# A change to a kernel

A Trainium2 kernel in Tile for eight cores. Each change is traced through the code before it is run; then its result is given, and at the end why.

## The inputs

From the reference program:

~~~python
kernel_name = 'mk_adaln_d1_jaxref_r4_eddf33'
~~~

The reference program's inputs, by name, type and shape, before any split over the cores:

~~~text
L0_attn_x: bfloat16 [16, 1024, 256]
L0_attn_q_w: bfloat16 [256, 256]
L0_attn_q_b: bfloat16 [256]
L0_attn_k_w: bfloat16 [256, 256]
L0_attn_k_b: bfloat16 [256]
L0_attn_v_w: bfloat16 [256, 256]
L0_attn_v_b: bfloat16 [256]
L0_attn_o_w: bfloat16 [256, 256]
L0_attn_o_b: bfloat16 [256]
L0_ffn_w_gate: bfloat16 [704, 256]
L0_ffn_w_up: bfloat16 [704, 256]
L0_ffn_w_down: bfloat16 [256, 704]
L0_c: bfloat16 [16, 256]
L0_wmod: bfloat16 [256, 1536]
~~~

## The kernel

This version passes the check below. Parts that the changes do not touch are left out, as marked.

~~~python
import numpy as np
import concourse.bass as bass
import concourse.tile as tile
from concourse import mybir
from contextlib import ExitStack
F32 = mybir.dt.float32
BF = mybir.dt.bfloat16
F16 = mybir.dt.float16
I32 = mybir.dt.int32
I16 = mybir.dt.int16
ACT = mybir.ActivationFunctionType
OP = mybir.AluOpType
X = mybir.AxisListType.X
D, H, HD, S, I = 256, 16, 16, 1024, 704
CR = 63
def input_shard_spec():
    ax = ("core_a", "core_b", "hbm")
    return {
        "L0_attn_x": (ax, None, None),
        "L0_c": (ax, None),
        "L0_ffn_w_gate": (ax, None),
        "L0_ffn_w_up": (ax, None),
        "L0_ffn_w_down": (ax, None),
    }
def _consts(nc):
# ... lines 26 to 28 left out
    hi = ali.astype(np.float16)
    lo = (ali - hi.astype(np.float32)).astype(np.float16)
# ... lines 31 to 41 left out
    B = -60000.0
    msk = np.stack([np.where(f > p, B, 0.0), np.where(f > p + 64, B, 0.0),
                    np.where(p > f, B, 0.0), np.where(p + 64 > f, B, 0.0)], 1)
    msk = np.concatenate([msk, msk], 0).astype(np.float16)
    i64 = np.concatenate([np.eye(64), np.eye(64)], 0).astype(np.float16)
# ... lines 47 to 49 left out
    c["msk"] = nc.inline_tensor(msk, name="c_msk")
    c["i64"] = nc.inline_tensor(i64, name="c_i64")
# ... lines 52 to 56 left out
    def __init__(self):
        self.t = {"PE": 0.0, "ACT": 0.0, "DVE": 0.0, "POOL": 0.0}
        self.ready = {}
        self.cur = "main"
    def add(self, eng, cost, lat):
        t0 = max(self.t[eng], self.ready.get(self.cur, 0.0))
        self.t[eng] = t0 + cost
        self.ready[self.cur] = t0 + cost + lat
def _n(ap):
    n = 1
    for d in ap.shape[1:]:
        n *= d
    return n
class _Eng:
    def __init__(self, eng, plan, key):
        self._e, self._p, self._k = eng, plan, key
    def __getattr__(self, name):
# ... lines 74 to 77 left out
        def call(*a, **kw):
# ... lines 79 to 86 left out
            elif k == "DVE":
# ... lines 88 to 95 left out
                elif out.dtype == F16:
                    c = n * 0.0007 + 0.06
                else:
                    c = n * 0.00104 + 0.07
                p.add(k, c, 0.08)
            else:
                c = n * 0.0011 + 0.25 if name == "tensor_scalar" else n * 0.0021 + 0.1
                p.add(k, c, 0.15)
            return f(*a, **kw)
        return call
def kernel(tc, ins, outs):
    nc = tc.nc
    plan = _Plan()
    V, G, A, PE = (_Eng(e, plan, k) for e, k in ((nc.vector, "DVE"), (nc.gpsimd, "POOL"), (nc.scalar, "ACT"), (nc.tensor, "PE")))
    SP = nc.sync
# ... lines 111 to 113 left out
    with ExitStack() as es:
        cp = es.enter_context(tc.sbuf_pool(name="const", bufs=1))
        bp = es.enter_context(tc.sbuf_pool(name="batch", bufs=2))
        wp = es.enter_context(tc.sbuf_pool(name="work", bufs=2))
        pp = es.enter_context(tc.sbuf_pool(name="pexp", bufs=6))
        stp = es.enter_context(tc.psum_pool(name="st", bufs=3))
        op = es.enter_context(tc.psum_pool(name="acc", bufs=1))
        xp = es.enter_context(tc.psum_pool(name="mxp", bufs=1))
        mp = es.enter_context(tc.psum_pool(name="misc", bufs=2))
        def ps(shape, dt=F32):
            return mp.tile(shape, dt, name="mps", tag="mps")
        cs = cp.tile([2, D], BF, name="cs")
        SP.dma_start(cs[:], c_in[:, :])
        xs = []
        for b in range(2):
            xt = cp.tile([128, 8, D], BF, name=f"xt{b}")
            xs.append(xt)
        def load_x(b, q):
            SP.dma_start(xs[b][:, 4 * q:4 * q + 4, :], x_in[b, 512 * q:512 * q + 512, :].rearrange("(t p) f -> p t f", p=128))
        load_x(0, 0)
        wm = cp.tile([128, 2, 6 * D], BF, name="wm")
        A.dma_start(wm[:], ins["L0_wmod"].rearrange("(k p) f -> p k f", p=128))
        id32 = cp.tile([128, 128], F32, name="id32")
        id16 = cp.tile([128, 128], F16, name="id16")
        nid16 = cp.tile([128, 128], F16, name="nid16")
        msk = cp.tile([128, 4, 128], F16, name="msk")
        i64 = cp.tile([128, 64], F16, name="i64")
        A.dma_start(id32[:], consts["id32"][:, :])
        SP.dma_start(id16[:], consts["id16"][:, :])
        wns = {}
        for nm in ("k", "q", "v", "o"):
            wn = wp.tile([128, 2, D], BF, name="wn", bufs=2)
            (A if nm in "qk" else SP).dma_start(wn[:], ins[f"L0_attn_{nm}_w"].rearrange("(k p) f -> p k f", p=128))
            wns[nm] = wn
        bcol = cp.tile([128, 3, 2], BF, name="bcol")
        for i, nm in enumerate(("q", "k", "v")):
            SP.dma_start(bcol[:, i, :], ins[f"L0_attn_{nm}_b"].rearrange("(k p) -> p k", p=128))
        SP.dma_start(nid16[:], consts["nid16"][:, :])
        SP.dma_start(msk[:], consts["msk"][:, :, :])
        SP.dma_start(i64[:], consts["i64"][:, :])
        idb = cp.tile([128, 128], BF, name="idb")
        V.tensor_copy(idb[:], id16[:])
        zero = cp.tile([128, 136], F16, name="zero")
        V.memset(zero[:], 0.0)
        QA, KA, VA = {}, {}, {}
        def alloc_attn(b, c):
            qa = bp.tile([128, 8, 512], F16, name="QA", bufs=2)
            ka = bp.tile([128, 8, 512], F16, name="KA", bufs=3)
            va = bp.tile([128, 4, H, HD + 1], F16, name="VA", bufs=4)
            for j in range(2):
                SP.dma_start(qa[64 * j + 48:64 * j + 64, :, :], consts["qaug"][j, :, :, :])
                SP.dma_start(ka[64 * j + 48:64 * j + 64, :, :], consts["kaug"][c, j, :, :, :])
            G.memset(va[:, :, :, HD:HD + 1], 1.0)
            QA[b, c], KA[b, c], VA[b, c] = qa, ka, va
        ct = cp.tile([2, D], F32, name="ct")
        A.activation(ct[:], cs[:], ACT.Tanh, scale=0.5)
        V.scalar_tensor_tensor(ct[:], ct[:], 1.0, cs[:], op0=OP.add, op1=OP.mult)
        c2 = ct
        V.tensor_scalar(c2[:], ct[:], 128.0, None, op0=OP.mult)
        sT = cp.tile([128, 2, 2], F32, name="sT")
        p0 = ps([128, 2, 2])
        for k in range(2):
            PE.transpose(p0[:, k, :], c2[:, 128 * k:128 * k + 128], id32[0:2, 0:2])
        V.tensor_copy(sT[:], p0[:])
        sH = cp.tile([128, 2, 2], F16, name="sH")
        sL = cp.tile([128, 2, 2], F16, name="sL")
        V.tensor_copy(sH[:], sT[:])
        V.tensor_sub(sL[:], sT[:], sH[:])
        modT = cp.tile([128, 4, 2], F32, name="modT")
# ... lines 183 to 190 left out
        ones = cp.tile([128, 128], F16, name="ones")
        V.memset(ones[:], 1.0)
        wT = {}
        def load_wT(nm):
            t = cp.tile([128, 2, D], BF, name=f"w{nm}T")
            p0 = ps([128, 2, D], BF)
            for k in range(2):
                for m in range(2):
                    PE.transpose(p0[:, k, 128 * m:128 * m + 128], wns[nm][:, m, 128 * k:128 * k + 128], idb[:])
            if nm == "q":
                A.activation(t[:], p0[:], ACT.Copy, scale=0.25)
            else:
                A.activation(t[:], p0[:], ACT.Copy)
            wT[nm] = t
        for nm in ("k", "q", "v"):
            load_wT(nm)
        bc32 = cp.tile([128, 3, 2], F32, name="bc32")
        V.tensor_copy(bc32[:], bcol[:])
        V.tensor_scalar(bc32[:, 0, :], bcol[:, 0, :], 0.25, None, op0=OP.mult)
        def ln_acc(mv, tiles, a, e):
            for i in range(a, e):
                st6 = wp.tile([128, 6], F32, name="st6", bufs=4)
                V.bn_stats(st6[:], tiles[i])
                V.bn_aggr(mv[:, i, :], st6[:])
        def ln_fin(mv, nt):
            v = wp.tile([128, 4], F32, name="lnv")
            y = wp.tile([128, 4], F32, name="lny")
            a = wp.tile([128, 4], F32, name="lna")
            nb = wp.tile([128, 4], F32, name="lnb")
            V.tensor_scalar(v[:, :nt], mv[:, :nt, 1], 1e-5, None, op0=OP.add)
            V.tensor_scalar(y[:, :nt].bitcast(I32), v[:, :nt].bitcast(I32), 1, None, op0=OP.logical_shift_right)
            V.tensor_scalar(y[:, :nt].bitcast(I32), y[:, :nt].bitcast(I32), -1.0, float(0x5F3759DF), op0=OP.mult, op1=OP.add)
            for _ in range(3):
# ... lines 224 to 226 left out
            V.scalar_tensor_tensor(nb[:, :nt], mv[:, :nt, 0], -1.0, y[:, :nt], op0=OP.mult, op1=OP.mult)
            return y, nb
        qk_ready = set()
        used = [0]
        pend1, pend2 = [], []
        freed = []
        def acq(k=0):
            while True:
                for t in [t for t in freed if t <= plan.t["PE"]]:
                    freed.remove(t)
                    used[0] -= 1
                if used[0] < (1 if pend1 else 2):
                    break
                yield
            used[0] += 1
        def rel(k=0):
            freed.append(plan.ready[plan.cur])
        def qkv(b, hf):
            sc = nc.dram_tensor(f"sc{b}{hf}", [2, 2, 256, 512], F16)
            tl = [xs[b][:, 4 * hf + t, :] for t in range(4)]
            mv = wp.tile([128, 4, 2], F32, name="mv", bufs=4)
            ln_acc(mv, tl, 0, 2)
# ... lines 249 to 252 left out
            hH = bp.tile([128, 2, 512], F16, name="hH")
            hL = bp.tile([128, 2, 512], F16, name="hL", bufs=1)
            nh = [wp.tile([128, 2, D], F32, name="hx", bufs=4) for _ in range(2)]
            for t in range(4):
                G.tensor_scalar(nh[t // 2][:, t % 2, :], tl[t], r[:, t:t + 1], nb[:, t:t + 1], op0=OP.mult, op1=OP.add)
            yield
            yield
            for k in range(2):
                yield from acq()
                p0 = ps([128, 512])
                for t in range(4):
                    PE.transpose(p0[:, 128 * t:128 * t + 128], nh[t // 2][:, t % 2, 128 * k:128 * k + 128], id32[:])
                yield
                h32 = wp.tile([128, 512], F32, name="h32")
                A.activation(hH[:, k, :], p0[:], ACT.Identity, bias=modT[:, k, b:b + 1], scale=modT[:, 2 + k, b:b + 1])
                A.activation(h32[:], p0[:], ACT.Identity, bias=modT[:, k, b:b + 1], scale=modT[:, 2 + k, b:b + 1])
                rel()
                G.tensor_sub(hL[:, k, :], h32[:], hH[:, k, :])
                yield
            alloc_attn(b, hf)
            for nm, dst, i in (("k", KA[b, hf], 1), ("q", QA[b, hf], 0)):
                for m in range(2):
                    hi = wp.tile([128, 512], F16, name="hi", bufs=3)
                    lo = wp.tile([128, 512], F16, name="lo", bufs=3)
                    yield from acq()
                    p0 = ps([128, 512])
                    nn = 0
                    for s_ in (hH, hL):
                        for k in range(2):
# ... lines 282 to 284 left out
                    bias = bc32[:, i, m:m + 1]
                    A.activation(hi[:], p0[:], ACT.Identity, bias=bias)
                    if (b, hf) == (0, 0):
                        V.scalar_tensor_tensor(lo[:], p0[:], bias, hi[:], op0=OP.add, op1=OP.subtract)
                    else:
                        f32 = wp.tile([128, 512], F32, name="h32")
                        A.activation(f32[:], p0[:], ACT.Identity, bias=bias)
                        G.tensor_sub(lo[:], f32[:], hi[:])
                    rel()
                    SP.dma_start(sc[i, 0, 128 * m:128 * m + 128, :], hi[:])
                    SP.dma_start(sc[i, 1, 128 * m:128 * m + 128, :], lo[:])
                    yield
                for s_, w in enumerate((0, 1, 0) if nm == "k" else (0, 0, 1)):
                    for j in range(2):
                        (A if (b, hf) == (0, 0) and j else SP).dma_start(dst[64 * j + 16 * s_:64 * j + 16 * s_ + 16, :, :],
                                     sc[i, w, :, :].rearrange("(g j d) c -> j d g c", j=2, d=16)[j])
            for t2 in range(2):
                yield from acq()
                p0 = ps([128, 2, D])
                for t in range(2):
                    for k in range(2):
                        o = 128 * (2 * t2 + t)
                        PE.matmul(p0[:, t, :], lhsT=hH[:, k, o:o + 128], rhs=wT["v"][:, k, :], start=k == 0, stop=k == 1)
                yield
                A.activation(VA[b, hf][:, 2 * t2:2 * t2 + 2, :, 0:HD], p0[:].rearrange("p t (h d) -> p t h d", d=HD), ACT.Copy)
                rel()
                yield
            qk_ready.add((b, hf))
        def max_ops(b, c, g):
            qa = QA[b, c]
            W = c + 1
            mx = wp.tile([128, 2, 4, W], F32, name=f"mx{c}", bufs=4)
            out_ = []
            def op(t, cc):
                nk = 512 if cc < c else 128 * (t + 1)
                last = cc == c
                px = xp.tile([128, 2, 512], F32, name="xps")
                for j in range(2):
                    o = 64 * j
                    PE.matmul(px[:, j, :nk], lhsT=qa[o:o + CR, g, 128 * t:128 * t + 128], rhs=KA[b, cc][o:o + CR, g, 0:nk],
                              start=True, stop=not last, tile_position=(o, 0), skip_group_check=True)
                if last:
                    for u in range(2):
                        for j in range(2):
                            o = 64 * j
                            PE.matmul(px[:, j, nk - 128 + 64 * u:nk - 64 + 64 * u], lhsT=msk[o:o + 64, 2 + u, :], rhs=i64[o:o + 64, :],
                                      start=False, stop=u == 1, tile_position=(o, 0), skip_group_check=True)
                V.tensor_reduce(mx[:, :, t, cc], px[:, :, :nk], axis=X, op=OP.max)
            def fin0():
                m16 = wp.tile([128, 8], F16, name="m16", bufs=6)
                if W == 1:
                    V.tensor_copy(m16[:], mx[:].rearrange("p j t w -> p (j t w)"))
                else:
                    V.tensor_tensor(m16[:].rearrange("p (j t) -> p j t", j=2), mx[:, :, :, 0], mx[:, :, :, 1], op=OP.max)
                return m16
            def fin1(m16):
                pT = ps([8, 128])
                PE.matmul(pT[:], lhsT=m16[:], rhs=nid16[:], start=True, stop=True)
                return pT
            def fin2(pT):
                mT = wp.tile([8, 128], F16, name="mT")
                V.tensor_copy(mT[:], pT[:])
                for j in range(2):
                    SP.dma_start(qa[64 * j + CR:64 * j + CR + 1, g, :], mT[4 * j:4 * j + 4, :])
            return [(op, t, cc) for t in range(4) for cc in range(W)], fin0, fin1, fin2
        def stage_max(b, c, gg):
            qa = QA[b, c]
            W = c + 1
            mx = wp.tile([128, 2, 2, 4, W], F32, name=f"mx{c}")
            for g2 in range(2):
                g = 2 * gg + g2
                for t in range(4):
                    for cc in range(W):
                        nk = 512 if cc < c else 128 * (t + 1)
                        for j in range(2):
                            o = 64 * j
                            p0 = xp.tile([128, 512], F32, name="xps")
                            last = cc == c
                            PE.matmul(p0[:, :nk], lhsT=qa[o:o + CR, g, 128 * t:128 * t + 128], rhs=KA[b, cc][o:o + CR, g, 0:nk],
                                      start=True, stop=not last, tile_position=(o, 0), skip_group_check=True)
                            if last:
                                for u in range(2):
                                    PE.matmul(p0[:, nk - 128 + 64 * u:nk - 64 + 64 * u], lhsT=msk[o:o + 64, 2 + u, :], rhs=i64[o:o + 64, :],
                                              start=False, stop=u == 1, tile_position=(o, 0), skip_group_check=True)
                            V.tensor_reduce(mx[:, j, g2, t, cc:cc + 1], p0[:, :nk], axis=X, op=OP.max)
            m16 = wp.tile([128, 16], F16, name="m16")
            if c == 0:
                V.tensor_copy(m16[:], mx[:].rearrange("p j g t w -> p (j g t w)"))
            else:
                V.tensor_tensor(m16[:].rearrange("p (j g t) -> p j g t", j=2, g=2), mx[:, :, :, :, 0], mx[:, :, :, :, 1], op=OP.max)
            pT = ps([16, 128])
            PE.matmul(pT[:], lhsT=m16[:], rhs=nid16[:], start=True, stop=True)
            mT = wp.tile([16, 128], F16, name="mT")
            V.tensor_copy(mT[:], pT[:])
            for j in range(2):
                SP.dma_start(qa[64 * j + CR:64 * j + CR + 1, 2 * gg:2 * gg + 2, :], mT[8 * j:8 * j + 8, :])
        Os, Ps, Abs = {}, {}, {}
        def qk_exp(b, c, g, kt):
            qa = QA[b, c]
            q0 = max(0, 128 * kt - 512 * c)
            n = 512 - q0
            ka = KA[b, kt // 4]
            kc = 128 * (kt % 4)
            sts = [stp.tile([128, 512], F32, name="sps") for j in range(2)]
            for j in range(2):
                o = 64 * j
                PE.matmul(sts[j][:, :n], lhsT=ka[o:o + 64, g, kc:kc + 128], rhs=qa[o:o + 64, g, q0:512],
                          start=True, stop=kt < 4 * c, tile_position=(o, 0), skip_group_check=True)
            if kt >= 4 * c:
                for u in range(2):
                    for j in range(2):
                        o = 64 * j
                        PE.matmul(sts[j][:, 64 * u:64 * u + 64], lhsT=msk[o:o + 64, u, :], rhs=i64[o:o + 64, :], start=False,
                                  stop=u == 1, tile_position=(o, 0), skip_group_check=True)
            pj = []
            for j in range(2):
                P = pp.tile([128, 512], BF, name="P")
                A.activation(P[:, :n], sts[j][:, :n], ACT.Exp)
                pj.append(P)
            Ps[b, c, g, kt] = pj
        def pv(b, c, g, kt):
            q0 = max(0, 128 * kt - 512 * c)
            if kt == 0:
                O = op.tile([128, 4, 2, HD + 1], F32, name="O")
                Os[b, c, g] = O
                PE.matmul(O[:].rearrange("p a b c -> p (a b c)"), lhsT=zero[:, 0:128], rhs=zero[:, 0:136], start=True, stop=False, skip_group_check=True)
            O = Os[b, c, g]
            pj = Ps.pop((b, c, g, kt))
            for j in range(2):
                for qt in range(q0 // 128, 4):
                    off = 128 * qt - q0
                    PE.matmul(O[:, qt, j, :], lhsT=pj[j][:, off:off + 128], rhs=VA[b, kt // 4][:, kt % 4, 2 * g + j, :],
                              start=False, stop=kt == 4 * c + qt, skip_group_check=True)
            if kt == 4 * c + 3:
                Ab = Abs[b, c]
                R = wp.tile([128, 4, 2], F32, name="R")
                V.reciprocal(R[:], O[:, :, :, HD])
                V.tensor_tensor(Ab[:, :, 32 * g:32 * g + 32].rearrange("p t (j d) -> p t j d", j=2), O[:, :, :, 0:HD],
                                R[:].unsqueeze(3).broadcast_to([128, 4, 2, HD]), op=OP.mult)
        C22 = float(2 ** 22)
        def quant32(src, dst, P, nb):
            mx = wp.tile([128, 32], F32, name="qmx", bufs=4)
            rs = wp.tile([128, 32], F32, name="qrs", bufs=4)
            V.tensor_reduce(mx[:P, :nb], src, axis=X, op=OP.max, apply_absolute_value=True)
            yield
            V.tensor_scalar(mx[:P, :nb], mx[:P, :nb], (1.0 + 2.0 ** -22) / 6.0, 1e-12, op0=OP.mult, op1=OP.max)
            yield
            V.reciprocal(rs[:P, :nb], mx[:P, :nb])
            y = wp.tile([128, 32, 16], F32, name="qy", bufs=4)
            m = wp.tile([128, 32, 16], F32, name="qm", bufs=4)
# ... lines 435 to 437 left out
            yield
            V.tensor_scalar(m[:P, :nb].bitcast(I32), y[:P, :nb].bitcast(I32), 0x7F800000, None, op0=OP.bitwise_and)
            yield
            V.tensor_scalar(m[:P, :nb], m[:P, :nb], 1.0, 1.5 * C22, op0=OP.max, op1=OP.mult)
            G.tensor_tensor(y[:P, :nb], y[:P, :nb], m[:P, :nb], op=OP.add)
            G.tensor_tensor(q[:P, :nb], y[:P, :nb], m[:P, :nb], op=OP.subtract)
# ... lines 444 to 447 left out
        def quant16(src, dst, nb):
            mx = wp.tile([128, 44], F32, name="hmx", bufs=4)
            rs = wp.tile([128, 44], F32, name="hrs", bufs=4)
# ... lines 451 to 455 left out
            y = wp.tile([128, 44, 16], F16, name="hy", bufs=4)
            m = wp.tile([128, 44, 16], F16, name="hm", bufs=4)
# ... lines 458 to 470 left out
        NW = 2 * 88 * 2 + 6 * 32
        wall = cp.tile([128, 8, NW], F16, name="wall")
        def ffn_weights():
            wmine = cp.tile([128, NW], F16, name="wmine")
            G.memset(wmine[:], 0.0)
            for i, nm in enumerate(("gate", "up")):
                wn = wp.tile([88, D], BF, name="fwn")
                SP.dma_start(wn[:], ins[f"L0_ffn_w_{nm}"][:, :])
                wq = wp.tile([88, D], F16, name="fwq")
# ... lines 480 to 488 left out
            wn = wp.tile([32, I], BF, name="fwn2", bufs=1)
            SP.dma_start(wn[:], ins["L0_ffn_w_down"][:, :])
            wq = wp.tile([32, I], F16, name="fwq2", bufs=1)
# ... lines 492 to 496 left out
            for k in range(6):
                P = 128 if k < 5 else 64
# ... lines 499 to 516 left out
        def w_gu(i, k, q):
            return wall[:, 2 * q:2 * q + 2, 176 * i + 88 * k:176 * i + 88 * k + 88]
        rowmod, woG, boG = {}, [], []
        def rowmods():
            sHB = wp.tile([128, 2, 2, 128], F16, name="xq", bufs=4)
            sLB = wp.tile([128, 2, 2, 128], F16, name="xq", bufs=4)
            sH32 = cp.tile([128, 2, 2], F32, name="sH32")
            sL32 = cp.tile([128, 2, 2], F32, name="sL32")
# ... lines 525 to 530 left out
            for b in range(2):
                for sec, nm in ((2, "ga"), (3, "sb"), (4, "cb"), (5, "gb")):
# ... lines 533 to 540 left out
                    t = cp.tile([128, D], F32, name=f"{nm}{b}")
# ... lines 542 to 545 left out
                    else:
                        sg = wp.tile([128, D], F32, name="y0", bufs=3)
                        mg = wp.tile([128, D], F32, name="y0", bufs=3)
# ... lines 549 to 559 left out
            obr = cp.tile([1, D], BF, name="obr")
            SP.dma_start(obr[:], ins["L0_attn_o_b"][:].unsqueeze(0))
            one1 = cp.tile([1, 128], BF, name="one1")
            V.memset(one1[:], 1.0)
            bvB = cp.tile([128, 2, 128], BF, name="bvB")
# ... lines 565 to 571 left out
            for b in range(2):
                t = wp.tile([128, D], F32, name="y0", bufs=3)
                V.tensor_tensor(t[:], pbo[:], rowmod["ga", b][:], op=OP.mult)
                bh = cp.tile([1, D], F16, name=f"boH{b}")
                bl = cp.tile([1, D], F16, name=f"boL{b}")
                V.tensor_copy(bh[:], t[0:1, :])
                V.tensor_sub(bl[:], t[0:1, :], bh[:])
                hl = cp.tile([2, D], F16, name=f"boG{b}")
# ... lines 580 to 584 left out
            for b in range(2):
                hi = cp.tile([128, 2, D], F16, name=f"woH{b}")
                lo = cp.tile([128, 2, D], F16, name=f"woL{b}")
                for k in range(2):
                    w32 = wp.tile([128, D], F32, name="y0", bufs=3)
# ... lines 590 to 594 left out
        def bcn(t, n):
            return t[:].unsqueeze(1).broadcast_to([128, n, D])
        def ffn(b, c, t0, n, pa=None, bk=0):
            pa = pa or ps
            Ab = Abs[b, c]
            x1 = bp.tile([128, 2, D], F32, name="x1", bufs=4)
# ... lines 601 to 606 left out
            aT = bp.tile([128, 2, 2, 128], F16, name="aT", bufs=3)
# ... lines 608 to 624 left out
            mv = wp.tile([128, 4, 2], F32, name="mv", bufs=4)
# ... lines 626 to 628 left out
            h2 = wp.tile([128, 2, D], F32, name="hx", bufs=4)
# ... lines 630 to 636 left out
            xq = wp.tile([128, 2, D], F16, name="xq", bufs=4)
# ... lines 638 to 644 left out
            xT = bp.tile([128, 2, 2, 128], F16, name="xT", bufs=4)
# ... lines 646 to 648 left out
            ym = bp.tile([128, 2, D], BF, name="ym", bufs=4)
            yms[b, c, t0] = ym
            hhs = {}
            def gu(t):
                hh = wp.tile([128, I], F16, name="hh", bufs=4)
                hhs[t] = hh
                for q in range(4):
                    yield from acq(bk)
                    pg = pa([128, 2, 176])
                    for i in range(2):
                        for k in range(2):
                            PE.matmul(pg[:, i, :].rearrange("p (r n) -> p r n", r=2), lhsT=xT[:, t, k, :], rhs=w_gu(i, k, q), start=k == 0, stop=k == 1)
                    yield
                    th = wp.tile([128, 176], F32, name="th")
                    A.activation(th[:], pg[:, 0, :], ACT.Tanh, scale=0.5)
                    V.scalar_tensor_tensor(th[:], th[:], 1.0, pg[:, 0, :], op0=OP.add, op1=OP.mult)
                    V.tensor_tensor(hh[:, 176 * q:176 * q + 176], th[:], pg[:, 1, :], op=OP.mult)
                    rel(bk)
                    yield
            def rest(t):
                hq = hhs[t]
                yield from quant16(hhs[t][:].rearrange("p (a e) -> p a e", e=16), hq[:].rearrange("p (a e) -> p a e", e=16), 44)
                yield from acq(bk)
                pT2 = pa([128, 6, 128], F16)
                for k in range(6):
                    P = 128 if k < 5 else 64
                    PE.transpose(pT2[:P, k, :], hq[:, 128 * k:128 * k + P], id16[:])
                yield
                hT = wp.tile([128, 6, 128], F16, name="hT", bufs=4)
                A.activation(hT[:, 0:5, :], pT2[:, 0:5, :], ACT.Copy)
                A.activation(hT[:64, 5, :], pT2[:64, 5, :], ACT.Copy)
                rel(bk)
                yield
                yield from acq(bk)
                p0 = pa([128, D])
                for k in range(6):
                    P = 128 if k < 5 else 64
                    PE.matmul(p0[:].rearrange("p (r n) -> p r n", r=8), lhsT=hT[:P, k, :], rhs=wall[:P, :, 352 + 32 * k:384 + 32 * k], start=k == 0, stop=k == 5)
                yield
                y0 = wp.tile([128, D], F32, name="y0", bufs=3)
                A.activation(y0[:], p0[:], ACT.Copy, scale=0.5)
                rel(bk)
                G.tensor_tensor(y0[:], y0[:], rowmod["gb", b][:], op=OP.mult)
                G.tensor_tensor(ym[:, t, :], y0[:], x1[:, t, :], op=OP.add)
            yield from gu(0)
            if n == 1:
                yield from rest(0)
            else:
                a, e = gu(1), rest(0)
                while a or e:
                    if a and next(a, 1):
                        a = None
                    if e and next(e, 1):
                        e = None
                    yield
                yield from rest(1)
            ready.append((b, c, t0, n))
        yms, ready = {}, []
        def gathers():
            while True:
# ... lines 709 to 713 left out
                every = nc.dram_tensor(f"ev{b}{c}{t0}", [8, 128, ns * D], BF)
                stack = ExitStack()
                cc = stack.enter_context(tc.collective(replica_groups=[list(range(8))], shared_outs=[every[:, :, :]], sems=1))
                (recv,) = cc.sems
                yield
                cc.remote_dma_broadcast_einops(every[:, :, :], ym[:, :ns, :].rearrange("p t f -> p (t f)"), remote_sem=recv, repeat="R p f -> S R p f")
                for _ in range(10 if not tail[0] else 0):
                    yield
                cc.wait_inc(recv, 16, acquire=[every[:, :, :]])
# ... lines 723 to 726 left out
                yield
        tail = [False]
        def run(*gens):
            for g_ in gens:
                yield from g_
        def waitfor(cond):
            while not cond():
                yield
        def lazy(f, *a):
            yield from f(*a)
        steps = [(b, c, g, kt) for b in range(2) for c in range(2) for g in range(8) for kt in range(4 * c + 4)]
        first = {}
        for i, (b, c, g, kt) in enumerate(steps):
            if kt == 0:
                first[b, c, g] = i
        LAT = 5
        load_x(0, 1)
        plan.cur = "P"
        for _ in qkv(0, 0):
            plan.t["PE"] = max(plan.t.values()) + 0.1
        load_x(1, 0)
        load_x(1, 1)
# ... lines 749 to 753 left out
        def pull_group():
            b, c, g = groups[gi[0]]
            gi[0] += 1
            ops, fin0, fin1, fin2 = max_ops(b, c, g)
            ln, S0 = 4 * c + 4, first[b, c, g]
            for k, o in enumerate(ops):
                maxq.append([S0 - LAT - ln + (k + 1) * ln / len(ops), o, (b, c, g, fin0, fin1, fin2) if k == len(ops) - 1 else None])
        crow = {}
        def max_fin(force=False):
            if pend2 and (force or plan.ready["fin"] <= plan.t["PE"]):
                plan.cur = "fin"
                key, f, pT = pend2.pop(0)
                f(pT)
                rel()
                crow[key] = plan.ready["fin"] + 2.9
                return True
            for t in [t for t in freed if t <= plan.t["PE"]]:
                freed.remove(t)
                used[0] -= 1
            if pend1 and not pend2 and used[0] < 2 and (force or pend1[0][3] <= plan.t["PE"]):
                key, f1, f2, _, m16 = pend1.pop(0)
                plan.cur = "fin"
                plan.ready["fin"] = 0.0
                used[0] += 1
                pend2.append((key, f2, f1(m16)))
                return True
            return False
        def do_max(i, force=False):
            if not maxq:
                if gi[0] == len(groups) or groups[gi[0]][:2] not in qk_ready:
                    return False
                pull_group()
            if len(pend1) >= 3 or maxq[0][0] > i or not (force or plan.ready.get("mx", 0) <= plan.t["PE"]):
                return False
            plan.cur = "mx"
            _, (f, t, cc), fin = maxq.pop(0)
            f(t, cc)
            if fin:
                m16 = fin[3]()
                pend1.append((fin[:3], fin[4], fin[5], plan.ready["mx"], m16))
            return True
        pro = run(rowmods(), ffn_weights(), qkv(0, 1))
        plan.cur = "P"
        while do_max(-1, True):
            while max_fin(True):
                pass
            plan.cur = "P"
            plan.t["PE"] = max(plan.t.values()) + 0.1
            for _ in range(4):
                next(pro, None)
        while max_fin(True) or pend1:
            plan.t["PE"] = max(plan.t.values()) + 0.1
        plan.cur = "P"
        for _ in pro:
            plan.t["PE"] = max(plan.t.values()) + 0.1
        t0_ = max(plan.t.values())
        for k in plan.t:
            plan.t[k] = t0_
        streams = {
            "Q": run(waitfor(att(0, 0)), lazy(qkv, 1, 0), waitfor(att(0, 1)), lazy(qkv, 1, 1)),
            "A": run(waitfor(att(0, 0)), lazy(ffn, 0, 0, 0, 2), waitfor(att(0, 1)),
                     lazy(ffn, 0, 1, 0, 2), waitfor(att(1, 0)), lazy(ffn, 1, 0, 0, 2)),
            "B": run(waitfor(att(0, 0)), lazy(ffn, 0, 0, 2, 2), waitfor(att(0, 1)),
                     lazy(ffn, 0, 1, 2, 2), waitfor(att(1, 0)), lazy(ffn, 1, 0, 2, 2)),
            "G": gathers(),
        }
        def idle():
            now = plan.t["PE"]
            plan.t["PE"] = min([t for t in [*plan.ready.values(), *freed] if t > now], default=now + 0.2)
        def pump(names):
            some = False
            for nm in names:
                if nm in streams and plan.ready.get(nm, 0) <= plan.t["PE"] + 0.05:
                    plan.cur = nm
                    before = dict(plan.t)
                    if next(streams[nm], 1) is not None:
                        del streams[nm]
                    some |= before != plan.t
            return some
        with tc.manual_schedule(engines={mybir.EngineType.PE, mybir.EngineType.Activation, mybir.EngineType.DVE, mybir.EngineType.Pool}):
            prev = None
            order = ["A", "B"]
            exps = [0.0] * 3
            for i, st_ in enumerate(steps):
                b, c, g, kt = st_
                if g == 0 and kt == 0:
                    Abs[b, c] = bp.tile([128, 4, D], F16, name="Ab")
                if kt == 0:
                    while (b, c, g) not in crow:
                        if not max_fin(True) and not do_max(i + 99, True):
                            if not pump(["Q", "A", "B"]):
                                idle()
                gate = max(exps[1], crow[b, c, g] if kt == 0 else 0.0)
                while plan.t["PE"] < gate:
                    order.reverse()
                    if not (max_fin() or do_max(i + 6) or pump(["Q"] + order)):
                        break
                key = f"s{i}"
                plan.cur = key
                plan.ready[key] = gate
                qk_exp(*st_)
                exps = [exps[2], plan.t["ACT"] - 0.45, plan.t["ACT"]]
                start = plan.t["PE"]
                next(streams["G"])
                while plan.t["PE"] < start + 0.9:
                    order.reverse()
                    if not (max_fin() | do_max(i + 4) | pump(["Q"] + order)):
                        break
                if prev:
                    plan.cur = pkey
                    pv(*prev)
                    if prev[2:] == (7, 4 * prev[1] + 3):
                        done_chunks.add(prev[:2])
                prev, pkey = st_, key
            plan.cur = pkey
            pv(*prev)
            done_chunks.add((1, 1))
            tail[0] = True
            todo = [0, 1, 2, 3]
            while len(streams) > 1 or ready or todo:
                while todo and len(streams) < 5:
                    t = todo.pop(0)
                    streams[f"T{t}"] = ffn(1, 1, t, 1)
                names = [n_ for n_ in streams if n_ != "G"]
                if not pump(names):
                    idle()
                next(streams["G"])
            for k in range(3):
                next(streams["G"])
~~~

## The check

Each version is built for the chip and then run in the instruction-level simulator with its race detector on. The run must end, and the outputs must be finite and agree with the reference within bounds. A version can fail by a data race, a semaphore race, a deadlock, NaN or inf, wrong values, a read of memory that it has not written, or a refusal by the build. The simulator fills memory that was never written with NaN and refuses most reads of bytes that still belong to an earlier tile. Tile gives a tile its slot at its first write; tiles of one tag take their slots in the order in which the code first writes them, while other ready work may be reordered; a deadlock over slots is found when the kernel is built.

## Change 1, to the kernel above

~~~diff
--- before.py
+++ after.py
@@ -115,13 +115,17 @@
         cp = es.enter_context(tc.sbuf_pool(name="const", bufs=1))
         bp = es.enter_context(tc.sbuf_pool(name="batch", bufs=2))
         wp = es.enter_context(tc.sbuf_pool(name="work", bufs=2))
-        pp = es.enter_context(tc.sbuf_pool(name="pexp", bufs=6))
-        stp = es.enter_context(tc.psum_pool(name="st", bufs=3))
+        pp = es.enter_context(tc.sbuf_pool(name="pexp", bufs=3))
+        stp = es.enter_context(tc.psum_pool(name="st", bufs=2))
         op = es.enter_context(tc.psum_pool(name="acc", bufs=1))
         xp = es.enter_context(tc.psum_pool(name="mxp", bufs=1))
-        mp = es.enter_context(tc.psum_pool(name="misc", bufs=2))
+        mp = es.enter_context(tc.psum_pool(name="misc", bufs=1))
         def ps(shape, dt=F32):
             return mp.tile(shape, dt, name="mps", tag="mps")
+        def ps1(shape, dt=F32):
+            return stp.tile(shape, dt, name="sps", tag="sps")
+        def ps2(shape, dt=F32):
+            return xp.tile(shape, dt, name="xps", tag="xps")
         cs = cp.tile([2, D], BF, name="cs")
         SP.dma_start(cs[:], c_in[:, :])
         xs = []
@@ -142,7 +146,7 @@
         SP.dma_start(id16[:], consts["id16"][:, :])
         wns = {}
         for nm in ("k", "q", "v", "o"):
-            wn = wp.tile([128, 2, D], BF, name="wn", bufs=2)
+            wn = wp.tile([128, 2, D], BF, name="wn", bufs=1)
             (A if nm in "qk" else SP).dma_start(wn[:], ins[f"L0_attn_{nm}_w"].rearrange("(k p) f -> p k f", p=128))
             wns[nm] = wn
         bcol = cp.tile([128, 3, 2], BF, name="bcol")
@@ -227,21 +231,25 @@
             V.scalar_tensor_tensor(nb[:, :nt], mv[:, :nt, 0], -1.0, y[:, :nt], op0=OP.mult, op1=OP.mult)
             return y, nb
         qk_ready = set()
-        used = [0]
+        used = [0, 0, 0]
+        CAP = (1, 2, 1)
         pend1, pend2 = [], []
-        freed = []
+        freed = [[], [], []]
+        def settle(k):
+            for t in [t for t in freed[k] if t <= plan.t["PE"]]:
+                freed[k].remove(t)
+                used[k] -= 1
         def acq(k=0):
             while True:
-                for t in [t for t in freed if t <= plan.t["PE"]]:
-                    freed.remove(t)
-                    used[0] -= 1
-                if used[0] < (1 if pend1 else 2):
+                settle(k)
+                if used[k] < CAP[k] and not (k == 0 and pend1):
                     break
                 yield
-            used[0] += 1
+            used[k] += 1
         def rel(k=0):
-            freed.append(plan.ready[plan.cur])
-        def qkv(b, hf):
+            freed[k].append(plan.ready[plan.cur])
+        def qkv(b, hf, pa=None, bk=0):
+            pa = pa or ps
             sc = nc.dram_tensor(f"sc{b}{hf}", [2, 2, 256, 512], F16)
             tl = [xs[b][:, 4 * hf + t, :] for t in range(4)]
             mv = wp.tile([128, 4, 2], F32, name="mv", bufs=4)
@@ -258,24 +266,24 @@
             yield
             yield
             for k in range(2):
-                yield from acq()
-                p0 = ps([128, 512])
+                yield from acq(bk)
+                p0 = pa([128, 512])
                 for t in range(4):
                     PE.transpose(p0[:, 128 * t:128 * t + 128], nh[t // 2][:, t % 2, 128 * k:128 * k + 128], id32[:])
                 yield
                 h32 = wp.tile([128, 512], F32, name="h32")
                 A.activation(hH[:, k, :], p0[:], ACT.Identity, bias=modT[:, k, b:b + 1], scale=modT[:, 2 + k, b:b + 1])
                 A.activation(h32[:], p0[:], ACT.Identity, bias=modT[:, k, b:b + 1], scale=modT[:, 2 + k, b:b + 1])
-                rel()
+                rel(bk)
                 G.tensor_sub(hL[:, k, :], h32[:], hH[:, k, :])
                 yield
             alloc_attn(b, hf)
             for nm, dst, i in (("k", KA[b, hf], 1), ("q", QA[b, hf], 0)):
                 for m in range(2):
-                    hi = wp.tile([128, 512], F16, name="hi", bufs=3)
-                    lo = wp.tile([128, 512], F16, name="lo", bufs=3)
-                    yield from acq()
-                    p0 = ps([128, 512])
+                    hi = wp.tile([128, 512], F16, name="hi", bufs=2)
+                    lo = wp.tile([128, 512], F16, name="lo", bufs=2)
+                    yield from acq(bk)
+                    p0 = pa([128, 512])
                     nn = 0
                     for s_ in (hH, hL):
                         for k in range(2):
@@ -290,7 +298,7 @@
                         f32 = wp.tile([128, 512], F32, name="h32")
                         A.activation(f32[:], p0[:], ACT.Identity, bias=bias)
                         G.tensor_sub(lo[:], f32[:], hi[:])
-                    rel()
+                    rel(bk)
                     SP.dma_start(sc[i, 0, 128 * m:128 * m + 128, :], hi[:])
                     SP.dma_start(sc[i, 1, 128 * m:128 * m + 128, :], lo[:])
                     yield
@@ -299,15 +307,15 @@
                         (A if (b, hf) == (0, 0) and j else SP).dma_start(dst[64 * j + 16 * s_:64 * j + 16 * s_ + 16, :, :],
                                      sc[i, w, :, :].rearrange("(g j d) c -> j d g c", j=2, d=16)[j])
             for t2 in range(2):
-                yield from acq()
-                p0 = ps([128, 2, D])
+                yield from acq(bk)
+                p0 = pa([128, 2, D])
                 for t in range(2):
                     for k in range(2):
                         o = 128 * (2 * t2 + t)
                         PE.matmul(p0[:, t, :], lhsT=hH[:, k, o:o + 128], rhs=wT["v"][:, k, :], start=k == 0, stop=k == 1)
                 yield
                 A.activation(VA[b, hf][:, 2 * t2:2 * t2 + 2, :, 0:HD], p0[:].rearrange("p t (h d) -> p t h d", d=HD), ACT.Copy)
-                rel()
+                rel(bk)
                 yield
             qk_ready.add((b, hf))
         def max_ops(b, c, g):
@@ -318,7 +326,7 @@
             def op(t, cc):
                 nk = 512 if cc < c else 128 * (t + 1)
                 last = cc == c
-                px = xp.tile([128, 2, 512], F32, name="xps")
+                px = xp.tile([128, 2, 512], F32, name="xps", tag="xps")
                 for j in range(2):
                     o = 64 * j
                     PE.matmul(px[:, j, :nk], lhsT=qa[o:o + CR, g, 128 * t:128 * t + 128], rhs=KA[b, cc][o:o + CR, g, 0:nk],
@@ -385,22 +393,19 @@
             n = 512 - q0
             ka = KA[b, kt // 4]
             kc = 128 * (kt % 4)
-            sts = [stp.tile([128, 512], F32, name="sps") for j in range(2)]
+            st = stp.tile([128, 2, 512], F32, name="sps", tag="sps")
             for j in range(2):
                 o = 64 * j
-                PE.matmul(sts[j][:, :n], lhsT=ka[o:o + 64, g, kc:kc + 128], rhs=qa[o:o + 64, g, q0:512],
+                PE.matmul(st[:, j, :n], lhsT=ka[o:o + 64, g, kc:kc + 128], rhs=qa[o:o + 64, g, q0:512],
                           start=True, stop=kt < 4 * c, tile_position=(o, 0), skip_group_check=True)
             if kt >= 4 * c:
                 for u in range(2):
                     for j in range(2):
                         o = 64 * j
-                        PE.matmul(sts[j][:, 64 * u:64 * u + 64], lhsT=msk[o:o + 64, u, :], rhs=i64[o:o + 64, :], start=False,
+                        PE.matmul(st[:, j, 64 * u:64 * u + 64], lhsT=msk[o:o + 64, u, :], rhs=i64[o:o + 64, :], start=False,
                                   stop=u == 1, tile_position=(o, 0), skip_group_check=True)
-            pj = []
-            for j in range(2):
-                P = pp.tile([128, 512], BF, name="P")
-                A.activation(P[:, :n], sts[j][:, :n], ACT.Exp)
-                pj.append(P)
+            pj = pp.tile([128, 2, 512], BF, name="P")
+            A.activation(pj[:, :, :n], st[:, :, :n], ACT.Exp)
             Ps[b, c, g, kt] = pj
         def pv(b, c, g, kt):
             q0 = max(0, 128 * kt - 512 * c)
@@ -413,7 +418,7 @@
             for j in range(2):
                 for qt in range(q0 // 128, 4):
                     off = 128 * qt - q0
-                    PE.matmul(O[:, qt, j, :], lhsT=pj[j][:, off:off + 128], rhs=VA[b, kt // 4][:, kt % 4, 2 * g + j, :],
+                    PE.matmul(O[:, qt, j, :], lhsT=pj[:, j, off:off + 128], rhs=VA[b, kt // 4][:, kt % 4, 2 * g + j, :],
                               start=False, stop=kt == 4 * c + qt, skip_group_check=True)
             if kt == 4 * c + 3:
                 Ab = Abs[b, c]
@@ -674,7 +679,7 @@
                     P = 128 if k < 5 else 64
                     PE.transpose(pT2[:P, k, :], hq[:, 128 * k:128 * k + P], id16[:])
                 yield
-                hT = wp.tile([128, 6, 128], F16, name="hT", bufs=4)
+                hT = wp.tile([128, 6, 128], F16, name="hT", bufs=3)
                 A.activation(hT[:, 0:5, :], pT2[:, 0:5, :], ACT.Copy)
                 A.activation(hT[:64, 5, :], pT2[:64, 5, :], ACT.Copy)
                 rel(bk)
@@ -742,7 +747,7 @@
         LAT = 5
         load_x(0, 1)
         plan.cur = "P"
-        for _ in qkv(0, 0):
+        for _ in qkv(0, 0, ps1, 1):
             plan.t["PE"] = max(plan.t.values()) + 0.1
         load_x(1, 0)
         load_x(1, 1)
@@ -767,10 +772,8 @@
                 rel()
                 crow[key] = plan.ready["fin"] + 2.9
                 return True
-            for t in [t for t in freed if t <= plan.t["PE"]]:
-                freed.remove(t)
-                used[0] -= 1
-            if pend1 and not pend2 and used[0] < 2 and (force or pend1[0][3] <= plan.t["PE"]):
+            settle(0)
+            if pend1 and not pend2 and used[0] < 1 and (force or pend1[0][3] <= plan.t["PE"]):
                 key, f1, f2, _, m16 = pend1.pop(0)
                 plan.cur = "fin"
                 plan.ready["fin"] = 0.0
@@ -819,7 +822,7 @@
         }
         def idle():
             now = plan.t["PE"]
-            plan.t["PE"] = min([t for t in [*plan.ready.values(), *freed] if t > now], default=now + 0.2)
+            plan.t["PE"] = min([t for t in [*plan.ready.values(), *freed[0], *freed[1], *freed[2]] if t > now], default=now + 0.2)
         def pump(names):
             some = False
             for nm in names:
@@ -833,17 +836,17 @@
         with tc.manual_schedule(engines={mybir.EngineType.PE, mybir.EngineType.Activation, mybir.EngineType.DVE, mybir.EngineType.Pool}):
             prev = None
             order = ["A", "B"]
-            exps = [0.0] * 3
+            exps = [0.0] * 2
             for i, st_ in enumerate(steps):
                 b, c, g, kt = st_
                 if g == 0 and kt == 0:
-                    Abs[b, c] = bp.tile([128, 4, D], F16, name="Ab")
+                    Abs[b, c] = bp.tile([128, 4, D], F16, name="Ab", bufs=4)
                 if kt == 0:
                     while (b, c, g) not in crow:
                         if not max_fin(True) and not do_max(i + 99, True):
                             if not pump(["Q", "A", "B"]):
                                 idle()
-                gate = max(exps[1], crow[b, c, g] if kt == 0 else 0.0)
+                gate = max(exps[0], crow[b, c, g] if kt == 0 else 0.0)
                 while plan.t["PE"] < gate:
                     order.reverse()
                     if not (max_fin() or do_max(i + 6) or pump(["Q"] + order)):
@@ -852,10 +855,10 @@
                 plan.cur = key
                 plan.ready[key] = gate
                 qk_exp(*st_)
-                exps = [exps[2], plan.t["ACT"] - 0.45, plan.t["ACT"]]
+                exps = [exps[1], plan.t["ACT"] + 0.1]
                 start = plan.t["PE"]
                 next(streams["G"])
-                while plan.t["PE"] < start + 0.9:
+                while plan.t["PE"] < start + 1.2:
                     order.reverse()
                     if not (max_fin() | do_max(i + 4) | pump(["Q"] + order)):
                         break
@@ -871,9 +874,9 @@
             tail[0] = True
             todo = [0, 1, 2, 3]
             while len(streams) > 1 or ready or todo:
-                while todo and len(streams) < 5:
+                while todo and sum(2 if n_ in "AB" else 1 for n_ in streams if n_ != "G") < 4:
                     t = todo.pop(0)
-                    streams[f"T{t}"] = ffn(1, 1, t, 1)
+                    streams[f"T{t}"] = ffn(1, 1, t, 1, *((ps1, 1), (ps1, 1), (ps2, 2), (ps, 0))[t])
                 names = [n_ for n_ in streams if n_ != "G"]
                 if not pump(names):
                     idle()
~~~

### Trace

1. The hunks in order.
   - Pools: `pexp` 6→3, `st` 3→2, `misc` 2→1. New helpers `ps1` (tag `sps`) and `ps2` (tag `xps`).
   - `wn` bufs 2→1.
   - `used`, `freed` become lists per pool, with `CAP = (1, 2, 1)` and `settle`.
   - `qkv` takes `pa, bk`; `hi`/`lo` bufs 3→2.
   - `xps` gets a tag. `qk_exp` uses one `[128, 2, 512]` PSUM tile and one paired `P`; `pv` indexes `pj[:, j, ...]`.
   - `hT` bufs 4→3. `qkv(0, 0, ps1, 1)`.
   - `max_fin` uses `settle(0)` and `used[0] < 1`; `idle` lists three `freed` lists.
   - `Ab` bufs 2→4; `gate`, `exps` and 0.9→1.2 alter emission order only.
   - Tail: weighted stream count; T0 and T1 on `ps1`, T2 on `ps2`, T3 on `ps`.

2. PSUM space. `sps` is 2·512·4 = 4096 B, two banks, times 2 bufs = 4 banks. `O` is 4·2·17·4 = 544 B, one bank. `xps` is two banks. `mps` is one. The total is 4+1+2+1 = 8, exactly the eight banks. The `ps1` tiles of `qkv` are 2048 B each and sit inside the first bank of a slot, so no matmul output crosses a bank.

3. SBUF. `wn` −1024 B, `hi` and `lo` −2048 B, `hT` −1536 B, `Ab` +2·2048 B = +4096 B. `P` was 6·1024 B and is now 3·2048 B. The net is −512 B per partition, so space does not grow.

4. `qk_exp`: could the two row tiles collide in one bank? `st[:, 0, :n]` occupies bytes 0–2047 and `st[:, 1, :n]` bytes 2048–4095, hence separate banks. The Trainium skill's PSUM page makes different row tiles writing one bank a hazard; here o=0 always writes bank 0 and o=64 always bank 1, the masks included. Each `start` matmul clears only its own bank, and the mask matmul with `start=False` adds over columns 0–127 just written (n is at least 128 on a diagonal tile).

5. The Exp reads `st[:, :, :n]` across two banks. The advanced-details page states that trn2 reads several PSUM banks in one instruction. For kt=3, c=0, n=128: columns 0–127 of both halves are written and only these are read, so no NaN fill enters. `pv` reads `pj[:, j, off:off+128]` with off+128 ≤ n; at kt=3, qt=3, off=0. All these bytes come from the same Exp.

6. Slots of `sps` and `P` in the attention loop. Step 0 takes slot 0, step 1 slot 1, and step 2 needs step 0's Exp, already emitted on ACT. `pv(prev)` comes after `qk_exp` of the next step, so two `P` tiles are live of three. Exp of step 3 waits for `pv` of step 0, emitted after `qk_exp` of step 1. No cycle at first, middle or last trips.

7. `wn` with one buffer: q is loaded by the ACT queue and waits for k's transposes. Those need an `mps` slot, which follows the `sT` tile, which needs `A.activation(ct[:], cs[:], ACT.Tanh...)`, later on ACT in the code. Were ACT kept in code order, this would be a cycle. These lines stand before `manual_schedule`, however. The q load has no slot, so it is not ready, while Tanh is ready from `cs` and may go ahead. Then c2, sT, the k transposes and the release follow, and q is written. v follows q, and o follows v. The key transposes need `idb` from `id16`, which uses no `wn` slot. Closed by that reordering.

8. One `mps` slot before the loop. `load_wT` writes and evacuates each tile before the next. The `modT` lines are left out, as are the PSUM lines of `rowmods` and `ffn_weights`; whether any hold two tiles at once is not printed.

9. The new cap: can `while max_fin(True) or pend1` spin for ever? It moves only PE time, not `pro`. Groups 0 and 1 have due values −8..−5 and −4..−1, so eight ops run, each followed by four `next(pro, None)`. After the last op, a generator holding bank 0 gets four steps. In `qkv`, one yield separates `acq` from `rel`, so it lets go within them. With `pend1` non-empty, `not (k == 0 and pend1)` stops a new hold. Then `settle(0)` frees the count once PE time passes, and `max_fin` runs. The printed generators close this; the hold lengths inside `rowmods` are unseen.

10. The cap inside the loop. A, B, Q and `fin` share one slot. Each tile's reader is emitted before `rel`, and the next `acq` comes later, so on PE, ACT and DVE every new write follows its release. `gu(1)` and `rest(0)` alternate, and the one waiting yields so the holder can finish. When `fin` waits, `pump(["Q", "A", "B"])` or `idle()` moves the holder and the clock.

11. `hi`/`lo` with two buffers: m=2 in sequence waits for the store from two tiles back on SP. That store needs only its own written tile. Nothing in it waits on the later write.

12. `hT` with three buffers and up to four T streams in the tail. Suppose T0–T2 hold `hT` and ACT stands at T3's copy. PE's next instructions are the final matmuls of T0–T2. They read finished `hT` tiles. T0's `p0` needs an `sps` slot, freed by its own `pT2` copy, earlier on ACT; T2's needs `xps`, freed likewise. One of these matmul groups therefore runs without the blocked copy, releases an `hT`, and ACT moves on. While A or B still runs, it counts 2 and its `rest` calls are sequential, so three holders are not exceeded.

13. Tail pools. `ps1` and `ps2` tiles come after every `qk_exp` and every max op, since all groups had to enter `crow`. `CAP[1]=2` matches `st` bufs 2 and `CAP[2]=1` matches `xps`. Leftover counts from `qkv(0, 0)` are cleared by `settle(1)`. Shapes such as `[128, 6, 128]` F16, 1536 B, fit one bank.

14. `Ab` with four buffers gives each of the four chunks its own slot, which loosens waits. Names `settle`, `CAP`, `ps1`, `ps2` are all defined before use, and `pa` is set by `pa or ps`.

15. Weighing: no printed line yields a race, stale read or wrong value. The riskiest new access is the paired Exp over two banks, closed by the per-j `start` matmuls over `:n`. The remaining exposure is a slot deadlock, from unseen double holds of `mps` or the single `wn`. The forecast is a pass, with deadlock as the runner-up.

Verdict before the run: it passes the check (chance of passing: 75 in 100).

### Result

The version passed the check.

## Why change 1 passed

A near version deadlocked:

~~~text
concourse.bass_interp.DeadlockException: Deadlock detected!
Tile O_4574 (needed by I-4575, InstMatmult from kernel.py::104) is waiting for a slot of tag 'O' (without tag= or offset=, a tile's tag is its name) of pool 'acc' (bufs=1); all of that tag's slots are held by O_4423.
Tile Ab_4225 (needed by I-4568, InstTensorTensor from kernel.py::104) is waiting for a slot of tag 'Ab' (without tag= or offset=, a tile's tag is its name) of pool 'batch' (bufs=2); all of that tag's slots are held by Ab_1581, Ab_3356.
If the tiles on a line above must be live at the same time, raise bufs= for their tag or give some of them another tag.
[cut]
~~~

From that version to this one:

~~~diff
--- before.py
+++ after.py
@@ -147,5 +147,5 @@
         wns = {}
         for nm in ("k", "q", "v", "o"):
-            wn = wp.tile([128, 2, D], BF, name="wn", bufs=2)
+            wn = wp.tile([128, 2, D], BF, name="wn", bufs=1)
             (A if nm in "qk" else SP).dma_start(wn[:], ins[f"L0_attn_{nm}_w"].rearrange("(k p) f -> p k f", p=128))
             wns[nm] = wn
@@ -281,6 +281,6 @@
             for nm, dst, i in (("k", KA[b, hf], 1), ("q", QA[b, hf], 0)):
                 for m in range(2):
-                    hi = wp.tile([128, 512], F16, name="hi", bufs=3)
-                    lo = wp.tile([128, 512], F16, name="lo", bufs=3)
+                    hi = wp.tile([128, 512], F16, name="hi", bufs=2)
+                    lo = wp.tile([128, 512], F16, name="lo", bufs=2)
                     yield from acq(bk)
                     p0 = pa([128, 512])
@@ -680,5 +680,5 @@
                     PE.transpose(pT2[:P, k, :], hq[:, 128 * k:128 * k + P], id16[:])
                 yield
-                hT = wp.tile([128, 6, 128], F16, name="hT", bufs=4)
+                hT = wp.tile([128, 6, 128], F16, name="hT", bufs=3)
                 A.activation(hT[:, 0:5, :], pT2[:, 0:5, :], ACT.Copy)
                 A.activation(hT[:64, 5, :], pT2[:64, 5, :], ACT.Copy)
@@ -841,5 +841,5 @@
                 b, c, g, kt = st_
                 if g == 0 and kt == 0:
-                    Abs[b, c] = bp.tile([128, 4, D], F16, name="Ab")
+                    Abs[b, c] = bp.tile([128, 4, D], F16, name="Ab", bufs=4)
                 if kt == 0:
                     while (b, c, g) not in crow:
@@ -875,5 +875,5 @@
             todo = [0, 1, 2, 3]
             while len(streams) > 1 or ready or todo:
-                while todo and len(streams) < 5:
+                while todo and sum(2 if n_ in "AB" else 1 for n_ in streams if n_ != "G") < 4:
                     t = todo.pop(0)
                     streams[f"T{t}"] = ffn(1, 1, t, 1, *((ps1, 1), (ps1, 1), (ps2, 2), (ps, 0))[t])
~~~

The place most likely to break was `Ab`. Chunk tiles are made once per (b, c), four in all, and `pv` writes each with `V.tensor_tensor(Ab[...], O[...], ...)`. The `ffn` streams read it later; those reading lines are left out.

In the near version `Ab` gives no `bufs`, as in the kernel before the change, so the pool's 2 applies. Its message shows Ab_4225 waiting while Ab_1581 and Ab_3356 hold both slots, likely chunk (1,1) behind (0,1) and (1,0). The message does not name chunks, but the gaps between the ids, 1775 and then 869, fit the 64 steps of (0,1) and the 32 of (1,0). I-4568, that `tensor_tensor`, cannot write, so O_4423 is not released, and I-4575, the first matmul of O_4574, waits on `acc` with `bufs=1`. Under `manual_schedule`, reads of the old `Ab` emitted later on PE or DVE stand behind these two; the message does not name the reader.

`A`, `B` and `Q` share the single `misc` bank, and nothing in the step loop waits for `ffn` of an old chunk before a later chunk that needs its slot. `bufs=4` gives each of the four chunks its own slot, so no `Ab` write waits for `ffn`. The rule comes from the message: a tile needs a free slot of its tag. Smaller `wn`, `hi`, `lo` and `hT` free 4608 B, more than the 4096 B that `Ab` gains.

On a chip. No chip run of this version is shown, and a pass in the simulator leaves that open.

The trace in hindsight. The forecast was right. Step 14 decided it: four slots for four chunks. It said only that this "loosens waits" and never asked whether two slots would suffice, so the real risk was closed without being recognised; step 15 named the paired Exp instead and placed the deadlock exposure in `mps` and `wn`.

The pass settles the doubts over `wn` (step 7), double holds of `mps` (steps 8 and 9) and `hT` (step 12) for the built schedule. Step 7 leaned on reordering before `manual_schedule`; steps 8 and 9 met left-out `rowmods` and `ffn_weights` lines. Step 12's claim that a final matmul group always precedes the blocked copy's dependents on PE was argued for one order of streams only.

To carry over. When a change leaves fewer PSUM slots to slow consumer streams under a manual schedule, count how many producer tiles (here `Ab`, one per chunk) can be live before their readers are emitted, and compare that with the tag's `bufs`.
